# A change to a kernel

A Trainium2 kernel in raw Bass. Each change is traced through the code before it is run; then its result is given, and at the end why.

## The inputs

From the reference program:

~~~python
kernel_name = 'mk_adj_preln_d4_adj_256_12f801'
~~~

The reference program's inputs, by name, type and shape:

~~~text
x: float32 [32, 512, 256]
adj: int32 [32, 512, 512]
L0_gnn_gamma1: float32 [256]
L0_gnn_beta1: float32 [256]
L0_gnn_gamma2: float32 [256]
L0_gnn_beta2: float32 [256]
L0_gnn_W1: float32 [256, 1024]
L0_gnn_b1: float32 [1024]
L0_gnn_W2: float32 [1024, 256]
L0_gnn_b2: float32 [256]
L1_gnn_W: float32 [256, 256]
L1_gnn_a: float32 [128, 4]
L2_gnn_W_proj: float32 [256, 256]
L2_gnn_attn_src: float32 [4, 64]
L2_gnn_attn_dst: float32 [4, 64]
L3_gnn_Wq: float32 [256, 256]
L3_gnn_bq: float32 [256]
L3_gnn_Wk: float32 [256, 256]
L3_gnn_bk: float32 [256]
L3_gnn_Wv: float32 [256, 256]
L3_gnn_bv: float32 [256]
L3_gnn_Wo: float32 [256, 256]
L3_gnn_bo: float32 [256]
~~~

## The kernel

This version passes the check below. Parts that the changes do not touch are left out, as marked.

~~~python
from contextlib import ExitStack
import numpy as np
import concourse.bass as bass
from concourse import mybir
F32 = mybir.dt.float32
BF16 = mybir.dt.bfloat16
I32 = mybir.dt.int32
ALU = mybir.AluOpType
ACT = mybir.ActivationFunctionType
AX = mybir.AxisListType
N = 512
D = 256
NT = 4
NB = 32
NS = 3
# ... lines 16 to 37 left out
        self.sem, self.per = sem, per
    def at(self, b, i):
        return self.sem, b * self.per + i + 1
class Landing:
    def __init__(self, sems, per=1):
        self.sems, self.per = sems, per
    def of(self, b):
        return self.sems[b % NS]
    def at(self, b):
        return self.sems[b % NS], 16 * self.per * (b // NS + 1)
# ... lines 48 to 60 stand in the diff
    def __init__(self, nc, ctx, x_d, adj_d, w_d, t_d, out_d):
        self.t_d = t_d
        self.nc, self.x_d, self.adj_d, self.w_d, self.out_d = nc, x_d, adj_d, w_d, out_d
        def sb(name, shape, dt=F32):
            return ctx.enter_context(nc.sbuf_tensor(name, shape, dt))
        def ps(name, shape=(128, 512), dt=F32):
            return ctx.enter_context(nc.psum_tensor(name, list(shape), dt))
        def sem(name):
            return ctx.enter_context(nc.semaphore(name))
        self.W = sb("W", [128, NKEPT])
        self.PP = sb("PP", [128, 8, N])
# ... lines 72 to 77 stand in the diff
        self.onesb = sb("onesb", [128, 128], BF16)
        self.unit = sb("unit", [128, 2, 32])
# ... lines 80 to 86 stand in the diff
        self.reach = sb("reach", [128, 8])
        self.S = ps("S", (128, 4, 512))
        self.O = [ps(f"O{i}") for i in range(2)]
        self.M = [ps(f"M{i}") for i in range(2)]
        self.sets = []
        for k in range(NS):
            s = Set()
            s.x = sb(f"x{k}", [128, NT, D])
            s.mT = sb(f"mT{k}", [128, NT, N], BF16)
            s.m3 = sb(f"m3{k}", [128, NT, N], BF16)
            s.z = sb(f"z{k}", [128, NT, D])
            s.hT = sb(f"hT{k}", [128, 2, N])
            s.V = sb(f"V{k}", [128, NT, D])
            s.g = sb(f"g{k}", [128, 4, N])
            s.adj = s.g[:, :, :].bitcast(I32)
            s.mk = s.V[:, :, :].rearrange("p t d -> p (t d)").bitcast(BF16).rearrange("p (t n) -> p t n", t=NT)
            s.st = sb(f"st{k}", [128, NT, 6])
            s.mv = sb(f"mv{k}", [128, NT, 2])
            s.ve = sb(f"ve{k}", [128, NT])
# ... lines 106 to 119 stand in the diff
            s.OT, s.DT = [s.g[:, 0, :], s.g[:, 2, :]], s.g[:, 3, :]
            s.OT3, s.DT3 = [s.g[:, 0, :], s.g[:, 1, :]], s.g[:, 3, :]
            s.rb = s.z[:, :, :].rearrange("p t d -> p (t d)").rearrange("p (t h r) -> p t h r", t=NT, h=4)
            s.qT, s.kT = s.g[:, 0:2, :], s.g[:, 2:4, :]
            self.sets.append(s)
        self.la = Landing([sem(f"s_la{k}") for k in range(NS)])
        self.lx = Landing([sem(f"s_lx{k}") for k in range(NS)])
        self.lw = {L: Landing([sem(f"s_lw{L}{k}") for k in range(NS)]) for L in (1, 2)}
        self.lt = {L: Landing([sem(f"s_lt{L}{k}") for k in range(NS)]) for L in (1, 2)}
        self.so = Landing([sem(f"s_so{k}") for k in range(NS)])
        self.lm = [Landing([sem(f"s_lm{i}{k}") for k in range(NS)], NT) for i in range(2)]
        self.w_first, self.w_kept = sem("s_wfirst"), sem("s_wkept")
        self.consts, self.wx_ready = sem("s_consts"), sem("s_wx")
        self.bvo, self.b_ready, self.gsum, self.groot, self.reached = (
            sem("s_bvo"), sem("s_bias"), sem("s_gsum"), sem("s_groot"), sem("s_reached"))
        self.chain_v, self.chain_a, self.chain_p = sem("s_chain_dve"), sem("s_chain_act"), sem("s_chain_pool")
        def signal(name):
            per = SIGNALS[name]
# ... lines 138 to 155 stand in the diff
            part(self, b, *which)
    return of_batch
class Steps:
    def __init__(self, e, k):
        self.e, self.k = e, k
        self.seen = {}
        self.freed = {}
        self.count = 0
        self.start()
    def wait_ge(self, sem, n):
        if n > self.seen.get(id(sem), 0):
            self.e.wait_ge(sem, n)
            self.seen[id(sem)] = n
    def take(self, name, release):
        if name in self.freed:
            self.wait_ge(*self.freed[name])
        self.freed[name] = release
    def start(self): pass
    def load(self, b): pass
    def masks(self, b, which): pass
    def masks_t(self, b, which): pass
    def diag(self, b): pass
    def stat0(self, b, t): pass
    def rs(self, b, i): pass
    def nb(self, b, i): pass
    def ln0(self, b, t): pass
    def stat1(self, b, t): pass
    def ln1(self, b, t): pass
# ... lines 184 to 189 stand in the diff
    def resid0(self, b): pass
    def ln2(self, b, t): pass
    def zb(self, b): pass
    def lnz(self, b, L, t): pass
    def tt(self, b, L, kc): pass
    def w1(self, b, mm): pass
    def w2(self, b, t): pass
    def w2s(self, b, t): pass
    def pj(self, b, L, t): pass
    def gmax(self, b, L): pass
    def gprep(self, b, L): pass
    def gvals(self, b, L): pass
    def grow(self, b, L): pass
    def trow(self, b, L): pass
    def tbc(self, b, L): pass
    def gw(self, b, L, c): pass
    def gpv(self, b, L, c): pass
    def gout(self, b, L, pr): pass
    def qk(self, b, i): pass
    def vp(self, b, tp): pass
    def sq3(self, b, kk): pass
# ... lines 211 to 216 stand in the diff
    def rb3(self, b, pr): pass
    def wo(self, b, tp): pass
    def store(self, b): pass
    def end(self): pass
class Pe(Steps):
    def start(self):
        e, k = self.e, self.k
        self.wait_ge(k.w_kept, 16)
        for kc in range(2):
            m = e.matmul(k.M[0][:, 0:256], k.w("bvc")[:, kc:kc + 1].to_broadcast([128, 128]), k.wv("Wo")[:, kc, :],
# ... lines 227 to 230 left out
    def qt(self, b, q):
        e, k, s = self.e, self.k, self.k.sets[b % NS]
        self.wait_ge(k.consts, NCONST)
        self.wait_ge(*k.v0.at(b, 3))
        self.take(f"M{q}", k.qtc.at(b, q))
        for t in range(NT):
            m = e.transpose(k.M[q][:, 128 * t:128 * t + 128], s.V[:, t, 128 * q:128 * q + 128], k.ident[:, :])
        m.then_inc(k.qt.sem, 1)
    @step
    def sc0(self, b, c):
        e, k, s = self.e, self.k, self.k.sets[b % NS]
        q, jt = c // 4, c % 4
        self.wait_ge(*k.qtc.at(b, q))
        for pair in range(2):
            self.take(f"S{pair}", k.e0.at(b, 2 * c + pair))
        for h4 in range(4):
            h = s.hT[32 * h4:32 * h4 + 32, q, :]
            m = e.matmul(k.S[:, h4, :], h[:, 128 * jt:128 * jt + 128], h, start=True, stop=True)
            if h4 % 2:
                m.then_inc(k.sc0.sem, 1)
    @step
    def pv0(self, b, c):
        e, k, s = self.e, self.k, self.k.sets[b % NS]
        q, jt = c // 4, c % 4
# ... lines 255 to 269 stand in the diff
        M = k.M[t % 2]
        self.take(f"M{t % 2}", k.nrm[L].at(b, t))
        if L == 0:
            self.wait_ge(*k.oc0.at(b, 1))
            self.wait_ge(*k.od0.at(b, 0))
        else:
            self.wait_ge(*k.goc[L].at(b, 1))
            self.wait_ge(*k.god[L].at(b, 0))
        for q in range(2):
# ... lines 279 to 284 left out
        m.then_inc(k.b2r[L].sem, 1)
    @step
    def tt(self, b, L, kc):
        e, k, s = self.e, self.k, self.k.sets[b % NS]
        src = s.z if L else s.V
        self.take(f"M{kc}", k.hv[L].at(b, kc))
        for t in range(NT):
            if L:
                self.wait_ge(*k.zr[L].at(b, t))
            else:
                self.wait_ge(*k.y0.at(b, t))
            m = e.transpose(k.M[kc][:, 128 * t:128 * t + 128], src[:, t, 128 * kc:128 * kc + 128], k.ident[:, :])
        m.then_inc(k.tt[L].sem, 1)
    @step
    def w1(self, b, mm):
        e, k, s = self.e, self.k, self.k.sets[b % NS]
        self.wait_ge(*k.hv[0].at(b, 1))
        self.take(f"M{mm % 2}", k.gelu.at(b, mm))
# ... lines 303 to 305 left out
        m.then_inc(k.w1.sem, 1)
    @step
    def w2(self, b, t):
        e, k = self.e, self.k
        w2 = k.w("W2").rearrange("p (c n) -> p c n", c=8)
        self.take(f"M{t % 2}", k.w2a.at(b, t))
        self.wait_ge(k.b_ready, 2)
        e.matmul(k.M[t % 2][:, 0:256], k.onesb[:, :], k.bias["b2"][:, :], start=True, stop=False)
        for kk in range(8):
            self.wait_ge(*k.gelu.at(b, kk))
            m = e.matmul(k.M[t % 2][:, 0:256], k.H[:, kk, 128 * t:128 * t + 128], w2[:, kk, :],
                         start=False, stop=(kk == 7))
        m.then_inc(k.w2.sem, 1)
    @step
    def pj(self, b, L, t):
        e, k, s = self.e, self.k, self.k.sets[b % NS]
        self.wait_ge(*k.hv[L].at(b, 1))
        self.wait_ge(k.wx_ready, 8)
        self.take(f"M{t % 2}", k.pjs[L].at(b, t))
# ... lines 325 to 327 left out
        m.then_inc(k.pj[L].sem, 1)
    @step
    def grow(self, b, L):
        e, k, s = self.e, self.k, self.k.sets[b % NS]
        self.wait_ge(k.consts, NCONST)
        self.wait_ge(*k.gtc[L].at(b, 0))
        self.take("M0", k.spc[L].at(b, 0))
        e.transpose(k.M[0][0:16, 0:128], s.tcg[:, 0, :, :].rearrange("p h t -> p (h t)"),
                    k.ident[:, :]).then_inc(k.srt[L].sem, 1)
    @step
    def gpv(self, b, L, c):
        e, k, s = self.e, self.k, self.k.sets[b % NS]
        pr, jp = c // 2, c % 2
        p = k.PG[jp]
        if jp == 0:
            self.take("O0", k.goc[L].at(b, pr))
        if c == 0:
            self.take("O1", k.god[L].at(b, 0))
        self.wait_ge(*k.gv[L].at(b, 0))
        for u in range(4):
            jt, hh = 2 * jp + u // 2, 2 * pr + u % 2
            self.wait_ge(*k.gm[L].at(b, 4 * c + u))
            for v in range(2):
                r = 64 * (u % 2) + 32 * v
                e.matmul(k.O[0][r:r + 32, :], s.V[:, jt, 64 * hh + 32 * v:64 * hh + 32 * v + 32], p[:, u, :],
# ... lines 353 to 359 stand in the diff
        e, k, s = self.e, self.k, self.k.sets[b % NS]
        mm = i % 2
        self.wait_ge(*k.hv[3].at(b, 1))
        self.take(f"M{mm}", k.qka.at(b, i))
        for kc in range(2):
            m = e.matmul(k.M[mm][:, :], k.wv("Wk" if i > 1 else "Wq")[:, kc, 128 * mm:128 * mm + 128], s.hT[:, kc, :],
                         start=(kc == 0), stop=(kc == 1))
        m.then_inc(k.qk.sem, 1)
    @step
    def vp(self, b, tp):
        e, k, s = self.e, self.k, self.k.sets[b % NS]
        self.wait_ge(*k.hv[3].at(b, 1))
        self.take(f"M{tp}", k.vva.at(b, tp))
        for t in (2 * tp, 2 * tp + 1):
            for kc in range(2):
                m = e.matmul(k.M[tp][:, 256 * (t % 2):256 * (t % 2) + 256], s.hT[:, kc, 128 * t:128 * t + 128],
                             k.wv("Wv")[:, kc, :], start=(kc == 0), stop=(kc == 1))
# ... lines 377 to 387 stand in the diff
        pr, jp = c // 2, c % 2
        self.wait_ge(*k.qka.at(b, 3))
        for ju in range(2):
            jt = 2 * jp + ju
            self.take(f"S{ju}", k.e3.at(b, 2 * c + ju))
            for h in range(2):
                r = 64 * h
                m = e.matmul(k.S[:, 2 * ju + h, :], s.kT[r:r + 64, pr, 128 * jt:128 * jt + 128], s.qT[r:r + 64, pr, :],
                             start=True, stop=True)
            m.then_inc(k.sc3.sem, 1)
    @step
    def pv3(self, b, c):
        e, k, s = self.e, self.k, self.k.sets[b % NS]
        pr, jp = c // 2, c % 2
        p = k.P[jp]
# ... lines 403 to 419 stand in the diff
        self.take("M0", k.r3.at(b, 0))
        self.wait_ge(*k.od3.at(b, 0))
        for t in range(NT):
            m = e.matmul(k.M[0][:, 4 * t:4 * t + 4], s.DT3[:, 128 * t:128 * t + 128],
                         k.e4[:, :, :].rearrange("p a b -> p (a b)"), start=True, stop=True)
        m.then_inc(k.den3.sem, 1)
    @step
    def rb3(self, b, pr):
        e, k, s = self.e, self.k, self.k.sets[b % NS]
        self.take(f"M{1 - pr}", k.o3.at(b, pr))
        self.wait_ge(*k.rbc.at(b, 0))
# ... lines 431 to 433 left out
        m.then_inc(k.rb3.sem, 1)
    @step
    def wo(self, b, tp):
        e, k, s = self.e, self.k, self.k.sets[b % NS]
        self.wait_ge(*k.o3.at(b, 1))
        self.take(f"M{tp}", k.woa.at(b, tp))
        self.wait_ge(k.b_ready, 2)
        for t in (2 * tp, 2 * tp + 1):
            e.matmul(k.M[tp][:, 256 * (t % 2):256 * (t % 2) + 256], k.onesb[:, :], k.bias["bo"][:, :],
# ... lines 443 to 446 left out
        m.then_inc(k.wo.sem, 1)
class Act(Steps):
# ... lines 449 to 451 left out
    def ln0(self, b, t):
        e, k, s = self.e, self.k, self.k.sets[b % NS]
        self.wait_ge(*k.nb[0].at(b, 0))
        if b >= NS:
            self.wait_ge(*k.woa.at(b - NS, 1))
        e.activation(s.z[:, t, :], s.x[:, t, :], ACT.Relu, bias=s.nb[:, t:t + 1],
                     scale=s.rs[:, t:t + 1]).then_inc(k.z0.sem, 1)
    @step
    def ln1(self, b, t):
        e, k, s = self.e, self.k, self.k.sets[b % NS]
        self.wait_ge(*k.nb[1].at(b, 0))
        self.wait_ge(*k.lm[1].at(b))
        e.activation(s.V[:, t, :], s.z[:, t, :], ACT.Identity, bias=s.nb[:, t:t + 1],
                     scale=s.rs[:, t:t + 1]).then_inc(k.v0.sem, 1)
    @step
    def qt(self, b, q):
        e, k, s = self.e, self.k, self.k.sets[b % NS]
        self.wait_ge(*k.qt.at(b, q))
        if b >= NS:
            self.wait_ge(*k.wo.at(b - NS, 1))
        e.activation(s.hT[:, q, :], k.M[q][:, :], ACT.Identity, bias=k.w("be1c")[:, q:q + 1],
                     scale=k.w("g1c")[:, q:q + 1]).then_inc(k.qtc.sem, 1)
    @step
    def sc0(self, b, c):
# ... lines 476 to 481 stand in the diff
            e.activation(p[:, 2 * pair:2 * pair + 2, :], k.S[:, 2 * pair:2 * pair + 2, :], ACT.Exp,
                         bias=k.reach[:, 7:8], scale=SC0).then_inc(k.e0.sem, 1)
    @step
    def out0(self, b, q):
        e, k, s = self.e, self.k, self.k.sets[b % NS]
        self.wait_ge(*k.pv0.at(b, 4 * q + 3))
# ... lines 488 to 493 stand in the diff
        e, k, s = self.e, self.k, self.k.sets[b % NS]
        self.wait_ge(*k.nb[2].at(b, 0))
        e.activation(s.V[:, t, :], s.z[:, t, :], ACT.Identity, bias=s.nb[:, t:t + 1],
                     scale=s.rs[:, t:t + 1]).then_inc(k.y0.sem, 1)
    @step
    def lnz(self, b, L, t):
        e, k, s = self.e, self.k, self.k.sets[b % NS]
        self.wait_ge(*k.nb[2 + L].at(b, 0))
        e.activation(s.z[:, t, :], s.x[:, t, :], ACT.Relu, bias=s.nb[:, t:t + 1],
                     scale=s.rs[:, t:t + 1]).then_inc(k.zr[L].sem, 1)
    @step
    def tt(self, b, L, kc):
        e, k, s = self.e, self.k, self.k.sets[b % NS]
        self.wait_ge(*k.tt[L].at(b, kc))
        if L:
            e.copy(s.hT[:, kc, :], k.M[kc][:, :]).then_inc(k.hv[L].sem, 1)
        else:
            e.activation(s.hT[:, kc, :], k.M[kc][:, :], ACT.Identity, bias=k.w("be2")[:, kc:kc + 1],
                         scale=k.w("g2")[:, kc:kc + 1]).then_inc(k.hv[L].sem, 1)
    @step
    def w1(self, b, mm):
        e, k = self.e, self.k
        self.wait_ge(*k.w1.at(b, mm))
        if b >= 1:
            self.wait_ge(*k.w2.at(b - 1, 3))
        e.activation(k.H[:, mm, :], k.M[mm % 2][:, :], ACT.Gelu,
                     bias=k.w("b1")[:, mm:mm + 1]).then_inc(k.gelu.sem, 1)
    @step
    def pj(self, b, L, t):
        e, k, s = self.e, self.k, self.k.sets[b % NS]
        self.wait_ge(*k.pj[L].at(b, t))
        e.copy(s.V[:, t, :], k.M[t % 2][:, 0:256]).then_inc(k.pjc[L].sem, 1)
    @step
    def gprep(self, b, L):
# ... lines 528 to 536 stand in the diff
    def grow(self, b, L):
        e, k, s = self.e, self.k, self.k.sets[b % NS]
        self.wait_ge(*k.srt[L].at(b, 0))
        if b >= NS:
            self.wait_ge(*k.lw[2].at(b - NS))
        if L == 2:
            self.wait_ge(*k.lw[1].at(b))
        e.copy(s.tr[:, :], k.M[0][0:16, 0:128]).then_inc(k.spc[L].sem, 1)
    @step
    def gout(self, b, L, pr):
        e, k, s = self.e, self.k, self.k.sets[b % NS]
        self.wait_ge(*k.gpv[L].at(b, 2 * pr + 1))
        e.copy(s.OT[pr], k.O[0][:, :]).then_inc(k.goc[L].sem, 1)
        if pr:
            e.copy(s.DT, k.O[1][:, :]).then_inc(k.god[L].sem, 1)
    @step
    def qk(self, b, i):
        e, k, s = self.e, self.k, self.k.sets[b % NS]
        mm = i % 2
        self.wait_ge(*k.qk.at(b, i))
        e.activation((s.kT if i > 1 else s.qT)[:, mm, :], k.M[mm][:, :], ACT.Identity,
                     bias=k.w("bk" if i > 1 else "bq")[:, mm:mm + 1]).then_inc(k.qka.sem, 1)
    @step
    def vp(self, b, tp):
        e, k, s = self.e, self.k, self.k.sets[b % NS]
        self.wait_ge(*k.vp.at(b, tp))
        e.copy(s.V[:, 2 * tp:2 * tp + 2, :], k.M[tp][:, :].rearrange("p (t d) -> p t d", t=2)).then_inc(k.vva.sem, 1)
    @step
# ... lines 565 to 578 stand in the diff
            e.activation(p[:, 2 * ju:2 * ju + 2, :], k.S[:, 2 * ju:2 * ju + 2, :], ACT.Exp, bias=s.sh[:, 2 + pr:3 + pr],
                         scale=SC3).then_inc(k.e3.sem, 1)
    @step
    def out3(self, b, pr):
        e, k, s = self.e, self.k, self.k.sets[b % NS]
# ... lines 584 to 589 stand in the diff
        e, k, s = self.e, self.k, self.k.sets[b % NS]
        self.wait_ge(*k.r3.at(b, 0))
        e.copy(s.rb, s.rd[:, :, :, None].to_broadcast([128, NT, 4, 64])).then_inc(k.rbc.sem, 1)
class Dve(Steps):
    def chained(self, ins):
        ins.then_inc(self.k.chain_v, 1)
        self.count += 1
        return self.k.chain_v, self.count
    def start(self):
# ... lines 599 to 601 left out
        for L, (gw, a_s, a_d) in {1: ("GW1", "as1", "ad1"), 2: ("GW2", "as2", "ad2")}.items():
            e.tensor_copy(k.wx[L][:, :, 0:256], k.wv(gw))
            for cc in range(2):
                for i, av in enumerate((a_s, a_d)):
                    z = self.chained(e.tensor_tensor(k.wtmp, k.w(gw)[:, 256 * cc:256 * cc + 256], k.w(av), ALU.mult))
                    self.wait_ge(*z)
                    r = e.tensor_reduce(k.wx[L][:, cc, 256 + 4 * i:260 + 4 * i],
                                        k.wtmp.rearrange("p (h d) -> p h d", h=4), AX.X, ALU.add)
# ... lines 610 to 612 left out
        self.wait_ge(k.consts, NCONST)
        self.wait_ge(k.bvo, 1)
        self.part("b2", k.w("b2"))
        c = self.chained(e.tensor_tensor(k.wtmp, k.w("bo"), k.M[0][:, 0:256], ALU.add))
        self.wait_ge(*c)
        self.part("bo", k.wtmp)
        for i, name in enumerate(("g1", "be1r")):
# ... lines 620 to 622 left out
            c = self.chained(e.tensor_reduce(k.reach[:, i:i + 1], k.wtmp, AX.X, ALU.add if i else ALU.max))
            self.wait_ge(*c)
        e.tensor_scalar(k.reach[:, 2:4], k.reach[:, 0:2], 1e-30, None, ALU.add).then_inc(k.gsum, 1)
# ... lines 626 to 628 left out
        c = self.chained(e.scalar_tensor_tensor(out=k.reach[:, 6:7], in0=k.reach[:, 2:3], scalar=float(np.sqrt(D)),
                                                in1=k.reach[:, 3:4], op0=ALU.mult, op1=ALU.add))
# ... lines 631 to 633 left out
        c = self.chained(e.tensor_scalar(k.reach[:, 1:2], k.reach[:, 0:1], SC0, -ROOM, ALU.mult, ALU.add))
# ... lines 635 to 648 left out
    def stats(self, s, src, t, i):
# ... lines 650 to 653 left out
        if t == NT - 1:
            r.then_inc(k.stat[i].sem, 1)
    @step
    def masks(self, b, which):
# ... lines 658 to 661 left out
        elif b >= NS:
            self.wait_ge(*k.pv3.at(b - NS, 3))
        e.tensor_scalar(s.mk[:, :, :], s.adj, 0.0, None, ALU.not_equal if which else ALU.is_gt).then_inc(k.mk.sem, 1)
    @step
    def diag(self, b):
        e, k, s = self.e, self.k, self.k.sets[b % NS]
        self.wait_ge(k.consts, NCONST)
        self.wait_ge(*k.lm[1].at(b))
        for jt in range(NT):
            d = s.m3[:, jt, 128 * jt:128 * jt + 128]
            r = e.tensor_tensor(d, d, k.identb[:, :], ALU.max)
        r.then_inc(k.diag.sem, 1)
# ... lines 674 to 679 left out
    def nb(self, b, i):
        e, k, s = self.e, self.k, self.k.sets[b % NS]
        if i == 1:
            self.wait_ge(*k.z0.at(b, 3))
        self.wait_ge(*k.rs[i].at(b, 0))
        e.scalar_tensor_tensor(out=s.nb[:, :], in0=s.mv[:, :, 0], scalar=-1.0, in1=s.rs[:, :], op0=ALU.mult,
                               op1=ALU.mult).then_inc(k.nb[i].sem, 1)
    @step
    def stat1(self, b, t):
        k, s = self.k, self.k.sets[b % NS]
        self.wait_ge(*k.z0.at(b, t))
        self.stats(s, s.z, t, 1)
    @step
    def sc0(self, b, c):
        e, k, s = self.e, self.k, self.k.sets[b % NS]
        p, jt = k.P[c % 2], c % 4
        self.wait_ge(*k.lm[0].at(b))
        for pair in range(2):
            self.wait_ge(*k.e0.at(b, 2 * c + pair))
# ... lines 699 to 704 stand in the diff
        hd = 64 if L else 32
        heads = D // hd
        self.wait_ge(*k.b2r[L].at(b, t))
        if L:
            c = self.chained(e.reciprocal(s.ri[:, t, 0:4], M[:, 256:260]))
        else:
            den = M[:, 256:384].rearrange("p (h r) -> p r h", r=32)[:, 0:2, :]
            c = self.chained(e.reciprocal(s.ri[:, t, :].rearrange("p (q h) -> p q h", q=2), den))
        self.wait_ge(*c)
        e.tensor_tensor(s.V[:, t, :].rearrange("p (h d) -> p h d", d=hd),
                        M[:, 0:256].rearrange("p (h d) -> p h d", d=hd),
                        s.ri[:, t, 0:heads, None].to_broadcast([128, heads, hd]), ALU.mult).then_inc(k.nrm[L].sem, 1)
    @step
    def fin(self, b, L, t):
        e, k, s = self.e, self.k, self.k.sets[b % NS]
        src = s.x if L else s.z
        if not L:
            self.wait_ge(*k.zb.at(b, 0))
        self.wait_ge(*k.nrm[L].at(b, t))
        e.tensor_tensor(src[:, t, :], src[:, t, :], s.V[:, t, :], ALU.add).then_inc(k.add[L].sem, 1)
        self.wait_ge(*k.add[L].at(b, t))
        self.stats(s, src, t, 3 + L if L else 2)
    @step
    def zb(self, b):
        e, k, s = self.e, self.k, self.k.sets[b % NS]
        self.wait_ge(k.w_kept, 16)
        self.wait_ge(*k.v0.at(b, 3))
        e.tensor_tensor(s.z[:, :, :], s.z[:, :, :], k.w("be1")[:, None, :].to_broadcast([128, NT, D]),
                        ALU.add).then_inc(k.zb.sem, 1)
    @step
    def resid0(self, b):
        e, k, s = self.e, self.k, self.k.sets[b % NS]
        self.wait_ge(*k.add[0].at(b, 3))
        e.tensor_tensor(s.x[:, :, :], s.x[:, :, :], s.z[:, :, :], ALU.add).then_inc(k.xx.sem, 1)
    @step
    def gvals(self, b, L):
        e, k, s = self.e, self.k, self.k.sets[b % NS]
        self.wait_ge(*k.gtc[L].at(b, 0))
        self.wait_ge(*k.pjc[L].at(b, 3))
        v = s.V[:, :, :].rearrange("p t (h d) -> p t h d", d=64)
        g = s.tcg[:, 2, :, :].rearrange("p h t -> p t h")
        e.tensor_tensor(v, v, g[:, :, :, None].to_broadcast([128, NT, 4, 64]),
                        ALU.mult).then_inc(k.gv[L].sem, 1)
    @step
    def w2(self, b, t):
        e, k, s = self.e, self.k, self.k.sets[b % NS]
        self.wait_ge(*k.w2.at(b, t))
        self.wait_ge(*k.xx.at(b, 0))
        e.tensor_tensor(s.x[:, t, :], s.x[:, t, :], k.M[t % 2][:, 0:256], ALU.add).then_inc(k.w2a.sem, 1)
    @step
    def w2s(self, b, t):
        k, s = self.k, self.k.sets[b % NS]
        self.wait_ge(*k.w2a.at(b, t))
        self.stats(s, s.x, t, 3)
    @step
    def pj(self, b, L, t):
        e, k, s = self.e, self.k, self.k.sets[b % NS]
        self.wait_ge(*k.pjc[L].at(b, t))
        e.tensor_copy(s.stt[:, t, :], k.M[t % 2][:, 256:264]).then_inc(k.pjs[L].sem, 1)
    @step
    def gmax(self, b, L):
        e, k, s = self.e, self.k, self.k.sets[b % NS]
        self.wait_ge(*k.pjs[L].at(b, 3))
        e.tensor_reduce(s.mx[:, 0:4], s.stt[:, :, 4:8].rearrange("p t h -> p h t"), AX.X,
                        ALU.max).then_inc(k.gmx[L].sem, 1)
    @step
    def gprep(self, b, L):
        e, k, s = self.e, self.k, self.k.sets[b % NS]
        self.wait_ge(*k.parg[L].at(b, 0))
        top = s.amx[:, 0:4, None].to_broadcast([128, 4, NT])
        e.tensor_tensor(s.tu[:, 0, :, :], s.stt[:, :, 0:4].rearrange("p t h -> p h t"), top, ALU.add)
# ... lines 776 to 779 left out
        e.tensor_scalar(s.ex[:, 2, :, :], s.tu[:, 1, :, :], -1.0, LOW, ALU.mult, ALU.max).then_inc(k.gex[L].sem, 1)
    @step
    def gw(self, b, L, c):
        e, k, s = self.e, self.k, self.k.sets[b % NS]
        pr, jp = c // 2, c % 2
        p = k.PG[jp]
        self.take(f"PG{jp}", k.gpv[L].at(b, c))
        self.wait_ge(*k.gtc[L].at(b, 0))
        self.wait_ge(*k.lm[0].at(b))
        self.wait_ge(*k.lt[L].at(b))
        for u in range(4):
            jt, hh = 2 * jp + u // 2, 2 * pr + u % 2
            e.scalar_tensor_tensor(out=p[:, u, :], in0=s.T[hh], scalar=s.tcg[:, 1, hh, jt:jt + 1], in1=s.mT[:, jt, :],
                                   op0=ALU.max, op1=ALU.mult).then_inc(k.gm[L].sem, 1)
    @step
    def sq3(self, b, kk):
        e, k, s = self.e, self.k, self.k.sets[b % NS]
        for pr in range(2):
            self.wait_ge(*k.sqm.at(b, 2 * kk + pr))
            e.tensor_reduce(s.mx[:, 2 * kk + pr:2 * kk + pr + 1], k.M[pr][:, :], AX.X, ALU.max).then_inc(k.mx3.sem, 1)
    @step
    def sh3(self, b):
        e, k, s = self.e, self.k, self.k.sets[b % NS]
        self.wait_ge(*k.mx3.at(b, 3))
        c = self.chained(e.tensor_tensor(s.sh[:, 0:2], s.mx[:, 0:2], s.mx[:, 2:4], ALU.add))
        self.wait_ge(*c)
        c = self.chained(e.tensor_scalar(s.sh[:, 4:6], s.sh[:, 0:2], SC3 / 2, -ROOM, ALU.mult, ALU.add))
        self.wait_ge(*c)
        e.tensor_scalar(s.sh[:, 2:4], s.sh[:, 4:6], 0.0, -1.0, ALU.max, ALU.mult).then_inc(k.sh3.sem, 1)
    @step
    def sc3(self, b, c):
        e, k, s = self.e, self.k, self.k.sets[b % NS]
        jp = c % 2
        p = k.P[jp]
        self.wait_ge(*k.diag.at(b, 0))
        for ju in range(2):
            jt = 2 * jp + ju
# ... lines 817 to 822 stand in the diff
        self.wait_ge(*k.den3.at(b, 0))
        e.reciprocal(s.rd[:, :, :], k.M[0][:, 0:16].rearrange("p (t h) -> p t h", t=NT)).then_inc(k.r3.sem, 1)
    @step
    def rb3(self, b, pr):
        e, k, s = self.e, self.k, self.k.sets[b % NS]
        self.wait_ge(*k.rb3.at(b, pr))
        e.tensor_tensor(s.hT[:, pr, :], s.OT3[pr], k.M[1 - pr][:, :], ALU.mult).then_inc(k.o3.sem, 1)
    @step
    def wo(self, b, tp):
        e, k, s = self.e, self.k, self.k.sets[b % NS]
        self.wait_ge(*k.wo.at(b, tp))
        xx = s.x[:, 2 * tp:2 * tp + 2, :]
        e.scalar_tensor_tensor(out=xx, in0=k.M[tp][:, :].rearrange("p (t d) -> p t d", t=2), scalar=0.0, in1=xx, op0=ALU.max, op1=ALU.add).then_inc(k.woa.sem, 1)
class Pool(Steps):
# ... lines 837 to 840 left out
    def start(self):
        e, k = self.e, self.k
        z = self.chained(e.memset(k.ident[:, :], 0.0))
        zb = self.chained(e.memset(k.identb[:, :], 0.0))
        z4 = self.chained(e.memset(k.e4[:, :, :], 0.0))
        zu = self.chained(e.memset(k.unit[:, :, :], 0.0))
        self.wait_ge(*z)
        e.affine_select(out=k.ident[:, :], in_=k.ident[:, :], compare_op=ALU.not_equal, fill=1.0, base=0,
                        pattern=[[-1, 128]], channel_multiplier=1).then_inc(k.consts, 1)
        self.wait_ge(*zb)
        e.affine_select(out=k.identb[:, :], in_=k.identb[:, :], compare_op=ALU.not_equal, fill=1.0, base=0,
                        pattern=[[-1, 128]], channel_multiplier=1).then_inc(k.consts, 1)
        self.wait_ge(*z4)
        for par in range(2):
            i = e.affine_select(out=k.e4[:, :, :], in_=k.e4[:, :, :], compare_op=ALU.not_equal, fill=1.0,
                                base=-64 * par, pattern=[[-1, 2], [-32, 2]], channel_multiplier=1)
            if not par:
                self.wait_ge(*self.chained(i))
        i.then_inc(k.consts, 1)
        self.wait_ge(*zu)
        for q in range(2):
            i = e.memset(k.unit[:, q, q:q + 1], 1.0)
# ... lines 863 to 870 stand in the diff
        self.wait_ge(k.consts, NCONST)
        e.tensor_tensor(k.reach[:, 4:6], k.reach[:, 2:4], k.nhalf[:, 0:2], ALU.pow).then_inc(k.groot, 1)
    @step
    def rs(self, b, i):
        e, k, s = self.e, self.k, self.k.sets[b % NS]
        self.wait_ge(k.consts, NCONST)
        self.wait_ge(*k.stat[i].at(b, 0))
        c = self.chained(e.tensor_scalar(s.ve[:, :], s.mv[:, :, 1], EPS, None, ALU.add))
        self.wait_ge(*c)
        e.tensor_tensor(s.rs[:, :], s.ve[:, :], k.nhalf[:, :], ALU.pow).then_inc(k.rs[i].sem, 1)
    @step
    def gmax(self, b, L):
        e, k, s = self.e, self.k, self.k.sets[b % NS]
        self.wait_ge(*k.gmx[L].at(b, 0))
        e.partition_all_reduce(s.amx[:, 0:4], s.mx[:, 0:4], 128, bass.bass_isa.ReduceOp.max).then_inc(k.parg[L].sem, 1)
class Sp(Steps):
# ... lines 887 to 891 left out
    def load(self, b):
        e, k, s = self.e, self.k, self.k.sets[b % NS]
        if b >= NS:
            self.wait_ge(*k.o3.at(b - NS, 1))
# ... lines 896 to 900 left out
    def masks_t(self, b, which):
        e, k, s = self.e, self.k, self.k.sets[b % NS]
        self.wait_ge(*k.mk.at(b, which))
        if b >= NS:
            self.wait_ge(*(k.m3.at(b - NS, 7) if which else k.gm[2].at(b - NS, 15)))
        dst = s.m3 if which else s.mT
        for t in range(NT):
            e.dma_start_transpose(dst[:, :, 128 * t:128 * t + 128], s.mk[:, t, :]).then_inc(k.lm[which].of(b), 16)
    @step
    def trow(self, b, L):
        e, k, s = self.e, self.k, self.k.sets[b % NS]
        self.wait_ge(*k.spc[L].at(b, 0))
        if b >= NS:
            self.wait_ge(*k.lt[L].at(b - NS))
        e.dma_start(k.t_d[b % NS, L].rearrange("h (t i) -> (h t) i", t=NT), s.tr[:, :]).then_inc(k.lw[L].of(b), 16)
    @step
    def tbc(self, b, L):
# ... lines 918 to 920 left out
        e.dma_start(s.g[:, :, :].rearrange("p h i -> p (h i)"),
                    row[None, :].to_broadcast([128, 4 * N])).then_inc(k.lt[L].of(b), 16)
    @step
    def store(self, b):
        e, k, s = self.e, self.k, self.k.sets[b % NS]
        self.wait_ge(*k.woa.at(b, 1))
# ... lines 927 to 930 left out
def program(do):
    for it in range(-1, NB + 2):
        a, p, r = it, it - 1, it - 2
        A = P = R = F = True
        if A:
            do.sc0(a, 0)
        for t in range(NT):
            if R:
                do.b2r(r, 2, t)
                do.fin(r, 2, t)
            if P:
                do.b2r(p, 1, t)
                do.fin(p, 1, t)
        if R:
            do.rs(r, 5)
        if P:
            do.rs(p, 4)
        if A:
            do.sc0(a, 1)
            do.pv0(a, 0)
        if R:
            do.nb(r, 5)
            for t in range(NT):
                do.lnz(r, 3, t)
        if P:
            do.nb(p, 4)
            for t in range(NT):
                do.lnz(p, 2, t)
        if R:
            do.tt(r, 3, 0)
# ... lines 961 to 967 stand in the diff
        if R:
            do.qk(r, 0)
            do.qk(r, 1)
        if A:
            do.sc0(a, 3)
            do.pv0(a, 2)
        if P:
            for t in range(NT):
                do.pj(p, 2, t)
# ... lines 977 to 983 stand in the diff
            do.qk(r, 3)
        if P:
            do.gprep(p, 2)
            do.gvals(p, 2)
            do.grow(p, 2)
            do.trow(p, 2)
            do.tbc(p, 2)
        if A:
            do.sc0(a, 5)
            do.pv0(a, 4)
        if R:
            do.sq3(r, 0)
# ... lines 996 to 1002 stand in the diff
            do.sh3(r)
# ... lines 1004 to 1010 stand in the diff
        if A:
            for t in range(NT):
                do.b2r(a, 0, t)
                do.fin(a, 0, t)
            do.rs(a, 2)
# ... lines 1016 to 1021 stand in the diff
            for t in range(NT):
# ... lines 1023 to 1037 stand in the diff
        if R:
            do.out3(r, 1)
        for c in range(4):
            if P:
                do.gw(p, 2, c)
            if A:
                do.w2(a, c)
                do.w2s(a, c)
            if P and c:
                do.gpv(p, 2, c - 1)
                if c == 2:
                    do.gout(p, 2, 0)
        if A:
            do.rs(a, 3)
        if P:
            do.gpv(p, 2, 3)
            do.gout(p, 2, 1)
        if R:
            do.den3(r)
            do.spread3(r)
            do.rb3(r, 0)
            do.rb3(r, 1)
            do.wo(r, 0)
            do.wo(r, 1)
# ... lines 1062 to 1065 left out
        if A:
            do.nb(a, 3)
            for t in range(NT):
                do.lnz(a, 1, t)
            do.tt(a, 1, 0)
            do.tt(a, 1, 1)
# ... lines 1072 to 1074 left out
        if A:
            for t in range(NT):
                do.pj(a, 1, t)
            do.gmax(a, 1)
        if F:
# ... lines 1080 to 1082 left out
            do.rs(a + 1, 0)
# ... lines 1084 to 1089 left out
        if F:
            do.nb(a + 1, 0)
            for t in range(NT):
                do.ln0(a + 1, t)
            do.diag(a + 1)
        if A:
            do.gw(a, 1, 0)
        if F:
            for t in range(NT):
                do.stat1(a + 1, t)
            do.rs(a + 1, 1)
        if A:
            do.gw(a, 1, 1)
            do.gpv(a, 1, 0)
        if F:
            do.nb(a + 1, 1)
            for t in range(NT):
                do.ln1(a + 1, t)
            do.zb(a + 1)
        if A:
            do.gw(a, 1, 2)
            do.gpv(a, 1, 1)
            do.gout(a, 1, 0)
        if F:
            do.qt(a + 1, 0)
        if A:
            do.gw(a, 1, 3)
            do.gpv(a, 1, 2)
        if F:
            do.qt(a + 1, 1)
        if A:
            do.gpv(a, 1, 3)
# ... lines 1122 to 1164 left out
def kernel(**inputs):
# ... lines 1166 to 1168 left out
    x_d = nc.dram_tensor("x_in", (NB, N, D), F32, kind="ExternalInput").ap()
    a_d = nc.dram_tensor("adj_in", (NB, N, N), I32, kind="ExternalInput").ap()
    w_d = nc.dram_tensor("w_in", (128, NCOL), F32, kind="ExternalInput").ap()
    o_d = nc.dram_tensor("out_0", (NB, N, D), F32, kind="ExternalOutput").ap()
    t_d = nc.dram_tensor("t_rows", (NS, 3, 4, N), F32, kind="Internal").ap()
# ... lines 1174 to 1178 left out
~~~

## The check

Each version is built for the chip and then run in the instruction-level simulator with its race detector on. The run must end, and the outputs must be finite and agree with the reference within bounds. A version can fail by a data race, a semaphore race, a deadlock, NaN or inf, wrong values, a read of memory that it has not written, or a refusal by the build. The simulator fills memory that was never written with NaN and refuses most reads of bytes that still belong to an earlier tile. The race detector takes semaphore waits and drains, with what follows from them, as order. Queue order serves between TensorE's matmuls and transposes, except in the row-tile case below; on another engine it does not order a compute instruction's write after an earlier compute instruction's read, whatever the distance. It also counts as data races, when nothing orders them, two engines on one PSUM bank and 32-partition quadrant, reads included; two matmuls from different row tiles of one tiling mode into one bank and quadrant; and two Pool instructions in which different Q7 cores both read or both write the same 16 partitions, the cores being counted from each operand's start partition. A wait on an engine's compute instruction covers its earlier compute instructions. Most reads of SBUF or PSUM bytes last written under another tensor's name are refused, padding included.

## Change 1, to the kernel above

~~~diff
--- before.py
+++ after.py
@@ -48,13 +48,13 @@
 class Set:
     pass
 SIGNALS = dict(
-    mk=2, diag=1, nb=(1, 0, 6), zb=1, m0=16, add=(4, 0, 3), nrm=(4, 0, 3), w2a=4, xx=1,
+    mk=2, diag=1, nb=(1, 0, 6), zb=1, m0=16, qa=8, qa3=4, add=(4, 0, 3), nrm=(4, 0, 3), w2a=4, xx=1,
     pjs=(4, 1, 3), gmx=(1, 1, 3), gex=(1, 1, 3), gv=(1, 1, 3), gm=(16, 1, 3), mx3=4, sh3=1,
     m3=8, r3=1, o3=2, woa=2, stat=(1, 0, 6),
     z0=4, v0=4, sqa=2, qtc=2, e0=16, oc0=2, od0=1, y0=4, zr=(4, 1, 4), hv=(2, 0, 4), gelu=8, pjc=(4, 1, 3), gtc=(1, 1, 3),
     spc=(1, 1, 3), goc=(2, 1, 3), god=(1, 1, 3), qka=4, vva=2, e3=8, oc3=2, od3=1, rbc=1,
-    qt=2, sc0=16, pv0=8, b2r=(4, 0, 3), tt=(2, 0, 4), w1=8, w2=4, pj=(4, 1, 3), srt=(1, 1, 3), gpv=(4, 1, 3), qk=4,
-    vp=2, sqm=4, sc3=8, pv3=4, den3=1, rb3=2, wo=2,
+    qt=2, sc0=16, pv0=8, dn0=4, b2r=(4, 0, 3), tt=(2, 0, 4), w1=8, w2=4, pj=(4, 1, 3), srt=(1, 1, 3), gpv=(4, 1, 3), qk=4,
+    vp=2, sqm=4, sc3=8, pv3=4, dn3=2, den3=1, rb3=2, wo=2,
     rs=(1, 0, 6), parg=(1, 1, 3),
 )
 class Kernel:
@@ -72,6 +72,8 @@
         self.Gf = self.PP[:, :, :].rearrange("p m n -> p (m n)")
         self.P = [self.PP[:, 0:4, :], self.PP[:, 4:8, :]]
         self.PG = [sb(f"PG{i}", [128, 4, N]) for i in range(2)]
+        self.Q = sb("Q", [128, 4, N])
+        self.Gp = [sb(f"Gp{i}", [128, NT, 4, 32]) for i in range(2)]
         self.H = sb("H", [128, 8, N])
         self.ident = sb("ident", [128, 128])
         self.identb = sb("identb", [128, 128], BF16)
@@ -80,7 +82,6 @@
         self.nhalf = sb("nhalf", [128, 4])
         self.e4 = sb("e4", [128, 2, 2])
         self.wx = {1: sb("wx1", [128, 2, 264]), 2: sb("wx2", [128, 2, 264])}
-        self.sq = sb("sq", [128, 2, N], BF16)
         self.wtmp = self.Gf[:, NFIRST:NFIRST + 256]
         self.hi, self.mid = (self.Gf[:, NFIRST + 256 + 128 * i:NFIRST + 384 + 128 * i].bitcast(BF16) for i in range(2))
         self.bias = {"b2": sb("b2s", [128, D], BF16), "bo": sb("bos", [128, D], BF16)}
@@ -106,14 +107,14 @@
             s.rs = sb(f"rs{k}", [128, NT])
             s.nb = sb(f"nb{k}", [128, NT])
             s.stt = sb(f"stt{k}", [128, NT, 8])
-            s.tr = sb(f"tr{k}", [16, 128])
+            s.tr = s.z[0:16, 0, 0:128]
+            s.sq = s.z[:, 0:2, :].rearrange("p t d -> p (t d)").bitcast(BF16).rearrange("p (c n) -> p c n", c=2)
             s.mx = sb(f"mx{k}", [128, 4])
             s.amx = sb(f"amx{k}", [128, 4])
             s.sh = sb(f"sh{k}", [128, 8])
             s.tu = sb(f"tu{k}", [128, 2, 4, NT])
             s.ex = sb(f"ex{k}", [128, 3, 4, NT])
             s.tcg = sb(f"tcg{k}", [128, 3, 4, NT])
-            s.Gp = sb(f"Gp{k}", [128, NT, 4, 32])
             s.rd = sb(f"rd{k}", [128, NT, 4])
             s.ri = sb(f"ri{k}", [128, NT, 8])
             s.T = [s.g[:, h, :] for h in range(4)]
@@ -138,18 +139,19 @@
             if isinstance(per, int):
                 return Signal(sem(f"s_{name}"), per)
             return {i: Signal(sem(f"s_{name}_{i}"), per[0]) for i in range(per[1], per[2])}
-        (self.mk, self.diag, self.nb, self.zb, self.m0, self.add, self.nrm, self.w2a, self.xx, self.pjs, self.gmx,
-         self.gex, self.gv, self.gm, self.mx3, self.sh3, self.m3, self.r3, self.o3, self.woa, self.stat, self.z0,
-         self.v0, self.sqa, self.qtc, self.e0, self.oc0, self.od0, self.y0, self.zr, self.hv, self.gelu, self.pjc,
-         self.gtc, self.spc, self.goc, self.god, self.qka, self.vva, self.e3, self.oc3, self.od3, self.rbc,
-         self.qt, self.sc0, self.pv0, self.b2r, self.tt, self.w1, self.w2, self.pj, self.srt, self.gpv, self.qk,
-         self.vp, self.sqm, self.sc3, self.pv3, self.den3, self.rb3, self.wo, self.rs, self.parg) = [signal(name) for name in SIGNALS]
+        (self.mk, self.diag, self.nb, self.zb, self.m0, self.qa, self.qa3, self.add, self.nrm, self.w2a, self.xx,
+         self.pjs, self.gmx, self.gex, self.gv, self.gm, self.mx3, self.sh3, self.m3, self.r3, self.o3, self.woa,
+         self.stat, self.z0, self.v0, self.sqa, self.qtc, self.e0, self.oc0, self.od0, self.y0, self.zr, self.hv,
+         self.gelu, self.pjc, self.gtc, self.spc, self.goc, self.god, self.qka, self.vva, self.e3, self.oc3,
+         self.od3, self.rbc, self.qt, self.sc0, self.pv0, self.dn0, self.b2r, self.tt, self.w1, self.w2, self.pj,
+         self.srt, self.gpv, self.qk, self.vp, self.sqm, self.sc3, self.pv3, self.dn3, self.den3, self.rb3,
+         self.wo, self.rs, self.parg) = [signal(name) for name in SIGNALS]
     def w(self, name):
         a, n = COL[name]
         return self.Gf[:, a:a + n] if (name, n) in FIRST else self.W[:, a:a + n]
     def wv(self, name):
         return self.w(name).rearrange("p (c n) -> p c n", c=2)
-NCONST = 11
+NCONST = 10
 def step(part):
     def of_batch(self, b, *which):
         if 0 <= b < NB:
@@ -184,6 +186,8 @@
     def qt(self, b, q): pass
     def sc0(self, b, c): pass
     def pv0(self, b, c): pass
+    def pa0(self, b, i): pass
+    def dn0(self, b, i): pass
     def out0(self, b, q): pass
     def b2r(self, b, L, t): pass
     def fin(self, b, L, t): pass
@@ -211,6 +215,8 @@
     def sh3(self, b): pass
     def sc3(self, b, c): pass
     def pv3(self, b, c): pass
+    def pa3(self, b, c): pass
+    def dn3(self, b, pr): pass
     def out3(self, b, pr): pass
     def den3(self, b): pass
     def spread3(self, b): pass
@@ -255,15 +261,21 @@
         p = k.P[c % 2]
         if jt == 0:
             self.take("O0", k.oc0.at(b, q))
-        if c == 0:
+        for h4 in range(4):
+            self.wait_ge(*k.m0.at(b, 2 * c + h4 // 2))
+            m = e.matmul(k.O[0][32 * h4:32 * h4 + 32, :], s.V[:, jt, 128 * q + 32 * h4:128 * q + 32 * h4 + 32],
+                         p[:, h4, :], start=(jt == 0), stop=(jt == NT - 1))
+        m.then_inc(k.pv0.sem, 1)
+    @step
+    def dn0(self, b, i):
+        e, k = self.e, self.k
+        if i == 0:
             self.take("O1", k.od0.at(b, 0))
         for h4 in range(4):
-            self.wait_ge(*k.m0.at(b, 2 * c + h4 // 2))
-            e.matmul(k.O[0][32 * h4:32 * h4 + 32, :], s.V[:, jt, 128 * q + 32 * h4:128 * q + 32 * h4 + 32],
-                     p[:, h4, :], start=(jt == 0), stop=(jt == NT - 1))
-        for h4 in range(4):
-            m = e.matmul(k.O[1][32 * h4:32 * h4 + 32, :], k.unit[:, q, :], p[:, h4, :], start=(c == 0), stop=(c == 7))
-        m.then_inc(k.pv0.sem, 1)
+            self.wait_ge(*k.qa.at(b, 2 * i + h4 // 2))
+            m = e.matmul(k.O[1][32 * h4:32 * h4 + 32, :], k.unit[:, i // 2, :], k.Q[:, h4, :],
+                         start=(i == 0), stop=(i == 3))
+        m.then_inc(k.dn0.sem, 1)
     @step
     def b2r(self, b, L, t):
         e, k, s = self.e, self.k, self.k.sets[b % NS]
@@ -353,7 +365,7 @@
                          start=(jt == 0), stop=(jt == NT - 1))
         for u in range(4):
             jt, hh = 2 * jp + u // 2, 2 * pr + u % 2
-            m = e.matmul(k.O[1][32 * u:32 * u + 32, :], s.Gp[:, jt, hh, :], p[:, u, :], start=(c == 0), stop=(c == 3))
+            m = e.matmul(k.O[1][32 * u:32 * u + 32, :], k.Gp[b % 2][:, jt, hh, :], p[:, u, :], start=(c == 0), stop=(c == 3))
         m.then_inc(k.gpv[L].sem, 1)
     @step
     def qk(self, b, i):
@@ -377,11 +389,11 @@
         m.then_inc(k.vp.sem, 1)
     @step
     def sq3(self, b, kk):
-        e, k = self.e, self.k
+        e, k, s = self.e, self.k, self.k.sets[b % NS]
         self.wait_ge(*k.sqa.at(b, kk))
         for pr in range(2):
             self.take(f"M{pr}", k.mx3.at(b, 2 * kk + pr))
-            e.matmul(k.M[pr][:, :], k.onesb[:, :], k.sq[:, pr, :], start=True, stop=True).then_inc(k.sqm.sem, 1)
+            e.matmul(k.M[pr][:, :], k.onesb[:, :], s.sq[:, pr, :], start=True, stop=True).then_inc(k.sqm.sem, 1)
     @step
     def sc3(self, b, c):
         e, k, s = self.e, self.k, self.k.sets[b % NS]
@@ -403,17 +415,22 @@
         self.wait_ge(*k.vva.at(b, 1))
         if jp == 0:
             self.take("O0", k.oc3.at(b, pr))
-        if c == 0:
-            self.take("O1", k.od3.at(b, 0))
         for ju in range(2):
             jt = 2 * jp + ju
             self.wait_ge(*k.m3.at(b, 2 * c + ju))
             for h in range(2):
-                e.matmul(k.O[0][64 * h:64 * h + 64, :], s.V[:, jt, 128 * pr + 64 * h:128 * pr + 64 * h + 64],
-                         p[:, 2 * ju + h, :], start=(jt == 0), stop=(jt == NT - 1))
+                m = e.matmul(k.O[0][64 * h:64 * h + 64, :], s.V[:, jt, 128 * pr + 64 * h:128 * pr + 64 * h + 64],
+                             p[:, 2 * ju + h, :], start=(jt == 0), stop=(jt == NT - 1))
+        m.then_inc(k.pv3.sem, 1)
+    @step
+    def dn3(self, b, pr):
+        e, k = self.e, self.k
+        if pr == 0:
+            self.take("O1", k.od3.at(b, 0))
         for u in range(4):
-            m = e.matmul(k.O[1][32 * u:32 * u + 32, :], k.unit[:, pr, :], p[:, u, :], start=(c == 0), stop=(c == 3))
-        m.then_inc(k.pv3.sem, 1)
+            self.wait_ge(*k.qa3.at(b, 2 * pr + u // 2))
+            m = e.matmul(k.O[1][32 * u:32 * u + 32, :], k.unit[:, pr, :], k.Q[:, u, :], start=(pr == 0), stop=(pr == 1))
+        m.then_inc(k.dn3.sem, 1)
     @step
     def den3(self, b):
         e, k, s = self.e, self.k, self.k.sets[b % NS]
@@ -476,6 +493,7 @@
         e, k, s = self.e, self.k, self.k.sets[b % NS]
         p = k.P[c % 2]
         self.take(f"P{c % 2}", k.pv0.at(b, c))
+        self.take(f"P{c % 2} added", k.qa.at(b, 2 * (c // 2) + 1))
         self.wait_ge(k.reached, 1)
         for pair in range(2):
             self.wait_ge(*k.sc0.at(b, 2 * c + pair))
@@ -488,6 +506,7 @@
         self.wait_ge(*k.mk.at(b, 1))
         e.activation(s.OT[q], k.O[0][:, :], ACT.Copy, scale=k.w("g1c")[:, q:q + 1]).then_inc(k.oc0.sem, 1)
         if q:
+            self.wait_ge(*k.dn0.at(b, 3))
             e.copy(s.DT, k.O[1][:, :]).then_inc(k.od0.sem, 1)
     @step
     def ln2(self, b, t):
@@ -528,9 +547,11 @@
         e, k, s = self.e, self.k, self.k.sets[b % NS]
         self.wait_ge(k.consts, NCONST)
         self.wait_ge(*k.gex[L].at(b, 0))
+        if L == 1 and b >= 2:
+            self.wait_ge(*k.gpv[2].at(b - 2, 3))
         e.activation(s.tcg[:, :, :, :], s.ex[:, :, :, :], ACT.Exp)
         for pr in range(2):
-            i = e.activation(s.Gp[:, :, 2 * pr:2 * pr + 2, pr].rearrange("p t h -> p h t"),
+            i = e.activation(k.Gp[b % 2][:, :, 2 * pr:2 * pr + 2, pr].rearrange("p t h -> p h t"),
                              s.ex[:, 2, 2 * pr:2 * pr + 2, :], ACT.Exp)
         i.then_inc(k.gtc[L].sem, 1)
     @step
@@ -565,14 +586,16 @@
     def sq3(self, b, kk):
         e, k, s = self.e, self.k, self.k.sets[b % NS]
         self.wait_ge(*k.qka.at(b, 2 * kk + 1))
-        self.take("sq", k.sqm.at(b, 2 * kk + 1))
-        e.activation(k.sq[:, :, :], s.kT if kk else s.qT, ACT.Square).then_inc(k.sqa.sem, 1)
+        if kk:
+            self.wait_ge(*k.sqm.at(b, 1))
+        e.activation(s.sq, s.kT if kk else s.qT, ACT.Square).then_inc(k.sqa.sem, 1)
     @step
     def sc3(self, b, c):
         e, k, s = self.e, self.k, self.k.sets[b % NS]
         pr, jp = c // 2, c % 2
         p = k.P[jp]
         self.take(f"P{jp}", k.pv3.at(b, c))
+        self.take(f"P{jp} added", k.qa3.at(b, c))
         self.wait_ge(*k.sh3.at(b, 0))
         for ju in range(2):
             self.wait_ge(*k.sc3.at(b, 2 * c + ju))
@@ -584,6 +607,7 @@
         self.wait_ge(*k.pv3.at(b, 2 * pr + 1))
         e.copy(s.OT3[pr], k.O[0][:, :]).then_inc(k.oc3.sem, 1)
         if pr:
+            self.wait_ge(*k.dn3.at(b, 1))
             e.copy(s.DT3, k.O[1][:, :]).then_inc(k.od3.sem, 1)
     @step
     def spread3(self, b):
@@ -699,6 +723,14 @@
             e.tensor_tensor(p[:, 2 * pair:2 * pair + 2, :], p[:, 2 * pair:2 * pair + 2, :],
                             s.mT[:, jt:jt + 1, :].to_broadcast([128, 2, N]), ALU.mult).then_inc(k.m0.sem, 1)
     @step
+    def pa0(self, b, i):
+        e, k = self.e, self.k
+        self.take("Q", k.dn0.at(b, i))
+        for pair in range(2):
+            self.wait_ge(*k.m0.at(b, 4 * i + 2 + pair))
+            u = slice(2 * pair, 2 * pair + 2)
+            e.tensor_tensor(k.Q[:, u, :], k.P[0][:, u, :], k.P[1][:, u, :], ALU.add).then_inc(k.qa.sem, 1)
+    @step
     def b2r(self, b, L, t):
         e, k, s = self.e, self.k, self.k.sets[b % NS]
         M = k.M[t % 2]
@@ -817,6 +849,15 @@
             self.wait_ge(*k.e3.at(b, 2 * c + ju))
             e.tensor_tensor(p[:, 2 * ju:2 * ju + 2, :], p[:, 2 * ju:2 * ju + 2, :],
                             s.m3[:, jt:jt + 1, :].to_broadcast([128, 2, N]), ALU.mult).then_inc(k.m3.sem, 1)
+    @step
+    def pa3(self, b, c):
+        e, k = self.e, self.k
+        pr, jp = c // 2, c % 2
+        p = k.P[jp]
+        if jp == 0:
+            self.take("Q", k.dn3.at(b, pr))
+        self.wait_ge(*k.m3.at(b, 2 * c + 1))
+        e.tensor_tensor(k.Q[:, 2 * jp:2 * jp + 2, :], p[:, 0:2, :], p[:, 2:4, :], ALU.add).then_inc(k.qa3.sem, 1)
     @step
     def den3(self, b):
         e, k, s = self.e, self.k, self.k.sets[b % NS]
@@ -863,8 +904,8 @@
         i.then_inc(k.consts, 1)
         e.memset(k.onesb[:, :], 1.0).then_inc(k.consts, 1)
         e.memset(k.nhalf[:, :], -0.5).then_inc(k.consts, 1)
-        for s in k.sets:
-            e.memset(s.Gp[:, :, :, :], 0.0).then_inc(k.consts, 1)
+        for gp in k.Gp:
+            e.memset(gp[:, :, :, :], 0.0).then_inc(k.consts, 1)
         for out in k.bias.values():
             e.memset(out[:, :], 0.0).then_inc(k.consts, 1)
         self.wait_ge(k.gsum, 1)
@@ -961,7 +1002,9 @@
             do.tt(r, 3, 1)
         if A:
             do.sc0(a, 2)
+            do.pa0(a, 0)
             do.pv0(a, 1)
+            do.dn0(a, 0)
         if P:
             do.tt(p, 2, 0)
             do.tt(p, 2, 1)
@@ -977,7 +1020,9 @@
             do.gmax(p, 2)
         if A:
             do.sc0(a, 4)
+            do.pa0(a, 1)
             do.pv0(a, 3)
+            do.dn0(a, 1)
             do.out0(a, 0)
         if R:
             do.qk(r, 2)
@@ -996,7 +1041,9 @@
             do.sq3(r, 1)
         if A:
             do.sc0(a, 6)
+            do.pa0(a, 2)
             do.pv0(a, 5)
+            do.dn0(a, 2)
         if R:
             do.vp(r, 0)
             do.vp(r, 1)
@@ -1004,7 +1051,9 @@
         if A:
             do.sc0(a, 7)
             do.pv0(a, 6)
+            do.pa0(a, 3)
             do.pv0(a, 7)
+            do.dn0(a, 3)
             do.out0(a, 1)
         if R:
             do.sc3(r, 0)
@@ -1016,6 +1065,7 @@
             do.resid0(a)
         if R:
             do.sc3(r, 1)
+            do.pa3(r, 0)
             do.pv3(r, 0)
         if A:
             do.nb(a, 2)
@@ -1023,15 +1073,20 @@
                 do.ln2(a, t)
         if R:
             do.sc3(r, 2)
+            do.pa3(r, 1)
             do.pv3(r, 1)
+            do.dn3(r, 0)
             do.out3(r, 0)
         if A:
             do.tt(a, 0, 0)
             do.tt(a, 0, 1)
         if R:
             do.sc3(r, 3)
+            do.pa3(r, 2)
             do.pv3(r, 2)
+            do.pa3(r, 3)
             do.pv3(r, 3)
+            do.dn3(r, 1)
         if A:
             for mm in range(8):
                 do.w1(a, mm)
~~~

### Trace

1. The diff, in order.
- SIGNALS gains qa=8, qa3=4 (DVE), dn0=4, dn3=2 (PE); the tuple of names is extended in the same places.
- New SBUF tensors Q [128,4,512] and two Gp; the shared sq is removed.
- s.tr and s.sq become views of s.z; the per-set Gp is removed; NCONST 11 to 10.
- Pe.pv0 and pv3 lose their O1 matmuls and the take of "O1"; new dn0 and dn3 write O1 from Q.
- Pe.gpv reads `k.Gp[b % 2]`; Pe.sq3 reads s.sq.
- Act.sc0 and sc3 take "P added"; out0 and out3 wait on dn0 and dn3; gprep writes `k.Gp[b % 2]`; sq3 writes s.sq.
- New Dve.pa0 and pa3 write Q.
- Pool memsets two Gp; program() gains the new calls.

2. Names and constants. The SIGNALS order is mk, diag, nb, zb, m0, qa, qa3, add, then pv0, dn0, b2r, then pv3, dn3, den3; the tuple follows it. The increments of consts are ident, identb, e4, unit, onesb, nhalf (6), two Gp, two bias tiles: 10, equal to NCONST. Increments per batch: pa0 4×2=8, dn0 4, pa3 4, dn3 2, all as declared.

3. Space per partition. Added: Q 8192 bytes and two Gp at 2048 each, 12288. Removed: sq 2048, three tr at 512, three Gp at 2048, 9728. Net growth is 2560 bytes. NKEPT is left out, so no total can be formed.

4. Values of dn0. pa0(i) adds P[0] and P[1], the chunks c=2i and 2i+1, both with q=i//2, matching `k.unit[:, i // 2, :]`. The matmul is linear, so the denominators are unchanged. In dn3, Q[0:2] is jt0+jt1 and Q[2:4] is jt2+jt3, with slot u holding head u%2, as before. Each matmul writes its own quadrant of O1, started at i==0 or pr==0.

5. pa0 reading P. For i=0 it waits m0 to 3 and 4; for i=3 to 15 and 16, the last multiplies of c=7. Both chunks are covered. Could Act overwrite P early? Act sc0(2) takes "P0 added", whose release was set at c=0 as qa.at(b,1), the second add of pa0(0). On DVE the order is sc0(2), then pa0(0), because program() calls `do.sc0(a, 2)` before `do.pa0(a, 0)`. This needs following.

6. Does that order form a cycle? Batch 0, with real values.
- Act sc0(0,0): takes "P0 added", no earlier release; it stores qa ≥ 0·8+1+1 = 2.
- Act sc0(0,2): `self.take(f"P{c % 2} added", ...)` finds the stored release and waits qa ≥ 2 before its two Exp activations, which raise e0 to 5 and 6.
- Dve sc0(0,2): `self.wait_ge(*k.e0.at(b, 2 * c + pair))` with c=2, pair=0 waits e0 ≥ 5.
- Dve pa0(0,0) holds the first two increments of qa and comes after Dve sc0(0,2) in the DVE stream.
The Trainium skill, "PSUM — Partial Sum Buffer", states that the ScalarE and VectorE queues are strict FIFO. The order therefore turns on where the inserted lines stand.

7. Position of the inserted lines. The first program hunk reads `do.sc0(a, 2)`, `do.pa0(a, 0)`, `do.pv0(a, 1)`, `do.dn0(a, 0)`. Each engine's class is passed through program(do), and Dve defines both sc0 and pa0, so its instructions are emitted in call order: sc0(0), sc0(1), sc0(2), pa0(0). The lines that run program() are left out; Steps provides an empty method for each step and each engine overrides its own, with no reordering printed. In it=0, DVE stops at e0 ≥ 5 with qa = 0. Act stops at qa ≥ 2 with e0 = 4. qa is raised only by pa0, and e0 only by Act.sc0. Neither can move.

8. Test of the index. The release stored at c is `k.qa.at(b, 2 * (c // 2) + 1)`, and take waits on the previous release under the same name. At c=0 the stored value is 2; at c=1, under "P1 added", it is also 2. At c=2 the wait is on "P0 added", value 2, not on a release of an earlier batch, since nothing precedes batch 0. A lower value would not help the logic: pa0(0) needs chunk 0 in P[0], which sc0(2) overwrites, so the add has to finish before that Exp. The wait is met only if pa0(0) is issued before DVE blocks on e0 ≥ 5, and it is not. The `seen` filter skips nothing, as qa has not been waited on and e0 was seen only to 4. The cycle is certain on every schedule.

9. Is anything met before it? In it=-1 only the batch 0 front runs, from load and masks through ln0, stat1, ln1 and zb to qt. These are unchanged. Pool's memsets of Gp are counted in consts. sc0(0,0) and sc0(0,1) on PE, Act and DVE add no wait yet. PE pv0(0,0) writes O0 only; PE sc0(0,2) takes S0 at e0 ≥ 3 and S1 at e0 ≥ 4, both reached. PE pv0(0,1) waits m0 ≥ 3 and 4, reached. PE dn0(0,0) then waits qa ≥ 1 and joins the stall. No access to Q, s.tr or s.sq, and none to Gp but Pool's memsets, happens before it.

10. The same pattern later. `do.sc0(a, 4)` precedes pa0(1) and waits qa ≥ 4; `do.sc0(a, 6)` precedes pa0(2) and waits qa ≥ 6. For layer 3, Act sc3(2) waits the release of c=0, qa3.at(b,0), raised by pa3(0), which stands before sc3(2); sc3(3) waits pa3(1), also earlier. That part has no cycle.

11. Remaining places, not reached.
- Gp: Act gprep(b,1) waits gpv[2].at(b-2,3), the last reader of the same buffer. gprep(b,2) follows pj(b,2) on PE through gex, after gpv(b,1,3).
- s.tr in z: Act grow waits srt, a PE transpose later than tt(b,L), the reader of z. The next lnz follows b2r, gpv, gw, lt, and the tbc waits are left out.
- s.sq in z: Act sq3 waits qka, which follows tt(b,3) on PE; `k.sqm.at(b, 1)` orders the second write. spread3 follows r3 and den3, later on PE than sq3.
- Q: take "Q" waits the previous dn0 or dn3 before each rewrite.
All new operands are fp32 or bf16 SBUF views starting at partition 0, legal for their engines.

12. Weighing. The cycle of steps 6 to 8 between Act sc0(0,2), waiting qa ≥ 2, and Dve sc0(0,2), waiting e0 ≥ 5 ahead of pa0(0,0), arises in batch 0 on every schedule, before any new buffer is read. A refusal for space is possible but cannot be shown, and the growth is small. The forecast is a deadlock.

Verdict before the run: it deadlocks (chance of passing: 3 in 100).

### Result

The version deadlocked.

~~~text
DeadlockException: Deadlock detected!
simulate(): machine quiescent with 41 timeline(s) still parked — deadlock:
  core 0 I-19843: parked on SemWait { wait: SyncWait { sync_type: semaphore, id: 149, ant_name: Some("s_qa"), wait_mode: sem_ge_imm, wait_value: Some(2), wait_reg: None }, receive_overhead_ns: 4 }
  core 0 I-26500: parked on SemWait { wait: SyncWait { sync_type: semaphore, id: 185, ant_name: Some("s_e0"), wait_mode: sem_ge_imm, wait_value: Some(5), wait_reg: None }, receive_overhead_ns: 7 }
  core 0 I-38675: parked on SemWait { wait: SyncWait { sync_type: semaphore, id: 177, ant_name: Some("s_stat_2"), wait_mode: sem_ge_imm, wait_value: Some(1), wait_reg: None }, receive_overhead_ns: 35 }
[cut]
~~~

## Trying a fix

Steps 6 to 8 found this. I-19843 is Act `sc0(0, 2)` at s_qa 2; I-26500 is Dve `sc0(0, 2)` at s_e0 5; I-38675, s_stat_2, waits downstream. The message is cut. The first three `pa0` calls must each precede the next `sc0`; step 10's two later places need it too.

~~~diff
--- before.py
+++ after.py
@@ -1002,6 +1002,6 @@
             do.tt(r, 3, 1)
         if A:
+            do.pa0(a, 0)
             do.sc0(a, 2)
-            do.pa0(a, 0)
             do.pv0(a, 1)
             do.dn0(a, 0)
@@ -1020,6 +1020,6 @@
             do.gmax(p, 2)
         if A:
+            do.pa0(a, 1)
             do.sc0(a, 4)
-            do.pa0(a, 1)
             do.pv0(a, 3)
             do.dn0(a, 1)
@@ -1041,6 +1041,6 @@
             do.sq3(r, 1)
         if A:
+            do.pa0(a, 2)
             do.sc0(a, 6)
-            do.pa0(a, 2)
             do.pv0(a, 5)
             do.dn0(a, 2)
~~~

Each moved `pa0` needs only multiplies of the two preceding chunks and an earlier `dn0` or `dn3`, all issued before it. The counter qa then reaches 2, 4 and 6 without a later Exp. The PE order, counts and space stay unchanged. The main risk is a hidden fault in the views of `s.z` or in the paired `Gp`, where `tbc` likely waits on lw; the printed waits appear to cover both. Chance of passing: 88 in 100.

The patched version passed the check.

The pass confirms that the build, `s.z` views, paired `Gp` and counts satisfy the check; it was not run on a chip. The patch cures the fault: each Exp that reuses P still waits for the add that reads it, and no part of the change is given up. The three swaps were run together, so none is proven alone. The forecast's word on `tbc` rested on left-out lines. No other printed place needs mending.

## Why change 1 failed

The rule comes from the code: a wait must not depend, through another engine, on an increment issued later in the same stream. The Trainium skill, "PSUM — Partial Sum Buffer", states that the VectorE and ScalarE queues are strict FIFO, so a chip would hang too (not run). Before the change, the only wait that guarded the reuse of P at this Exp was on PE's `pv0` of the older chunk, which needed multiplies already issued on DVE.

The trace in hindsight. Steps 6 and 7 decided the case and hold. Step 7 rested on left-out lines, those that run program() for each engine; the parked waits and the passing run agree with emission in call order. Step 3 could not form a space total; the build accepted the kernel. The repeats of step 10, at sc0(4) and sc0(6), are also removed in the patched version. The places of step 11 were not reached in the failing run, and its s.tr item rested on the left-out tbc waits; the patched version leaves those lines unchanged and satisfies the check, which settles nothing about the chip.

To carry over. When a change adds a new reader of a reused buffer and makes the next writer wait for it, list the reader's engine stream in call order. Check that the reader is issued before any wait on that engine that depends on the next write.
